# A change to a kernel

A Trainium2 kernel in raw Bass. Each change is traced through the code before it is run; then its result is given, and at the end why.

## The inputs

The reference program's inputs, by name, type and shape:

~~~text
L0_attn_x: float32 [8, 256, 128]
L0_attn_Wq: float32 [128, 128]
L0_attn_bq: float32 [128]
L0_attn_Wkd: float32 [128, 64]
L0_attn_bkd: float32 [64]
L0_attn_Wku: float32 [32, 256]
L0_attn_bku: float32 [256]
L0_attn_Wo: float32 [128, 128]
L0_attn_bo: float32 [128]
L0_ffn_shared_w1: float32 [512, 128]
L0_ffn_shared_b1: float32 [512]
L0_ffn_shared_w2: float32 [128, 512]
L0_ffn_shared_b2: float32 [128]
L0_ffn_router_w: float32 [8, 128]
L0_ffn_router_b: float32 [8]
L0_ffn_spec_w1: float32 [8, 512, 128]
L0_ffn_spec_b1: float32 [8, 512]
L0_ffn_spec_w2: float32 [8, 128, 512]
L0_ffn_spec_b2: float32 [8, 128]
L0_c: float32 [8, 128]
L0_wmod: float32 [128, 768]
L1_attn_alpha: float32 [1, 1, 128]
L1_attn_fc_w: float32 [128, 128]
L1_attn_fc_b: float32 [128]
L1_attn_fc_r_w: float32 [128, 128]
L1_attn_fc_r_b: float32 [128]
L1_attn_fc_i_w: float32 [128, 128]
L1_attn_fc_i_b: float32 [128]
L1_attn_fc_gate_w: float32 [128, 128]
L1_attn_fc_gate_b: float32 [128]
L1_attn_norm_w: float32 [128]
L1_attn_norm2_w: float32 [128]
L1_attn_mlp_gate_w: float32 [384, 128]
L1_attn_mlp_gate_b: float32 [384]
L1_attn_mlp_fc_w: float32 [384, 128]
L1_attn_mlp_fc_b: float32 [384]
L1_attn_out_w: float32 [128, 384]
L1_attn_out_b: float32 [128]
L1_ffn_Wg: float32 [128, 8]
L1_ffn_W1: float32 [8, 128, 256]
L1_ffn_W3: float32 [8, 128, 256]
L1_ffn_W2: float32 [8, 256, 128]
L1_c: float32 [8, 128]
L1_wmod: float32 [128, 768]
~~~

## The kernel

This version passes the check below. Parts that the changes do not touch are left out, as marked.

~~~python
import concourse.bass as bass
from concourse import mybir
from contextlib import ExitStack
TOK, D, BATCHES, SEQ = 2048, 128, 8, 256
BLK, NBLK = 512, 4
HEADS, HD, GROUPS = 16, 8, 4
UNITS = BATCHES * GROUPS
E0, F0 = 9, 512
E1, F1 = 8, 256
SCALE = HD ** -0.5
MASKED = -1e30
VECS = dict(bo=1, bq=4, q_sign=1, q_keep=1, k_keep=1, b1=4 * E0, pb=4, gb=3, fb=3,
            outb=1, alpha=1, norm=1, norm2=1, bkd=1, c=16, prio=8)
MATS = dict(wkd=64, wq=512, wo=512, router=8, wg=8, l1=4 * 128 + 3 * 384)
def columns(widths):
    at, out = 0, {}
    for name, width in widths.items():
        out[name] = at
        at += width
    return out, at
VAT, VN = columns(VECS)
MAT_AT, MN = columns(MATS)
def build(nc, xT, wmod, vecs, mats, kmats, rows, b2, w0, w1, comb0, comb1, outT):
    f32, r32, bf16 = mybir.dt.float32, mybir.dt.float32r, mybir.dt.bfloat16
    ALU, ACT, AX = mybir.AluOpType, mybir.ActivationFunctionType, mybir.AxisListType
    ctx = ExitStack()
    with ctx:
        def sb(name, shape, dt=f32):
            return ctx.enter_context(nc.sbuf_tensor(name, shape, dt))
        def sem(name):
            return ctx.enter_context(nc.semaphore(name))
        def f(ap):
            return ap.bitcast(f32)
        def blk(tile, t, n=BLK):
            return tile[:, t * n:(t + 1) * n]
        X = sb("X", [128, TOK])
        HN = sb("HN", [128, TOK])
        HH = sb("HH", [128, TOK], r32)
        HL = sb("HL", [128, TOK], r32)
        XC = sb("XC", [128, TOK])
        STAT = sb("STAT", [128, TOK])
        AR = sb("AR", [128, 17408])
        RA = sb("RA", [128, 8192], r32)
        WS = sb("WS", [128, 1024])
        WH = sb("WH", [128, 2, 1024], r32)
        WL = sb("WL", [128, 2, 1024], r32)
        V = sb("V", [128, VN])
        M = sb("M", [128, MN])
        LH = sb("LH", [128, MATS["l1"]], r32)
        LL = sb("LL", [128, MATS["l1"]], r32)
        KM = sb("KM", [65, 640])
        ROWS = sb("ROWS", [128, 136])
        B2 = sb("B2", [E0, 128])
        MOD = sb("MOD", [128, 2, 6, 8])
        MC = sb("MC", [128, 2, 2, 8])
        GS = sb("GS", [128, 2, 2, 8])
        GA = sb("GA", [128, 2, 2, 8])
        MG = sb("MG", [128, 2, 2, 8])
        BI = sb("BI", [128, 2, 4])
        SC = sb("SC", [128, 16])
        CON = sb("CON", [128, 4])
        OND = sb("OND", [128, 128])
        IDF = sb("IDF", [128, 128])
        IDB = sb("IDB", [128, 128], bf16)
        MQ = sb("MQ", [128, 256])
        MKK = sb("MKK", [128, 128], bf16)
        SP = sb("SP", [128, 4])
        PS = ctx.enter_context(nc.psum_tensor("PS", [128, 8, 512], f32))
        def vec(name, i=0):
            return V[:, VAT[name] + i:VAT[name] + i + 1]
        def mat(name, i=0, n=128):
            return M[:, MAT_AT[name] + i * n:MAT_AT[name] + (i + 1) * n]
        WMOD = AR[:, 0:1536]
        ON = AR[:, 0:8192].rearrange("p (g n) -> p g n", g=4)
        LAT = AR[0:65, 8192:10240]
        VALL = AR[:, 10240:12288].rearrange("p (i c) -> p i c", i=16)
        PR = AR[:, 12288:15360].rearrange("p (r j n) -> p r j n", r=2, j=4)
        VX = AR[:, 15360:17408].rearrange("p (b k n) -> p b k n", b=2, k=2)
        QKX = RA[:, 0:2048].rearrange("p (g k n) -> p g k n", g=4, k=2)
        QX, KX = QKX[:, :, 0, :], QKX[:, :, 1, :]
        QM = RA[:, 2048:2560].rearrange("p (r n) -> p r n", r=2)
        QKR = RA[:, 2560:3072].rearrange("p (k n) -> p k n", k=2)
        MASKED_S = STAT[:, 0:1024].rearrange("p (q j n) -> p q j n", q=2, j=2)
        QKT = sb("QKT", [128, 2, 256])
        KEPT = sb("KEPT", [128, 4])
        SIGNED = sb("SIGNED", [128, 4])
        NM = sb("NM", [128, 8])
        MP = sb("MP", [128, 2, 128], r32)
        OT = sb("OT", [128, 2, 256])
        SU = sb("SU", [128, 2, 256])
        G = AR[:, 0:2048].rearrange("p (c n) -> p c n", c=4)
        SG = AR[:, 2048:3072].rearrange("p (c n) -> p c n", c=2)
        YW = AR[:, 3072:4096].rearrange("p (r n) -> p r n", r=2)
        ACC = AR[:, 4096:6144]
        WB = AR[:, 6144:10240].rearrange("p (r n) -> p r n", r=2)
        CT = AR[:, 10240:12288]
        GH = RA[:, 0:4096].rearrange("p (r c n) -> p r c n", r=2, c=4)
        GL = RA[:, 4096:8192].rearrange("p (r c n) -> p r c n", r=2, c=4)
        R_, I_, GATE, HS, A_, SA = (AR[:, 2048 * i:2048 * (i + 1)] for i in range(6))
        H2 = AR[:, 12288:14336]
        GG = AR[:, 14336:15872].rearrange("p (c n) -> p c n", c=3)
        PF = AR[:, 15872:17408].rearrange("p (c n) -> p c n", c=3)
        RT = {n: AR[:, 12288 + 128 * i:12416 + 128 * i].rearrange("p (i e) -> p i e", e=8)
              for i, n in enumerate(("lg", "e", "k1", "k2", "e2", "w"))}
        RM = {n: sb("RM_" + n, [128, 16]) for n in ("m", "m1", "km1", "m2", "km2", "den")}
        COMB = sb("COMB", [128, 16, E0])
        in_x = [sem(f"in_x{t}") for t in range(NBLK)]
        in_vec, in_mod, in_mats, in_k, in_rows = map(sem, ("in_vec", "in_mod", "in_mats", "in_k", "in_rows"))
        const_done, ident_done, silu_done, mod_psum, mod_done, gate_done, sp_done = map(
            sem, ("const_done", "ident_done", "silu_done", "mod_psum", "mod_done", "gate_done", "sp_done"))
        mean_done, cen_done, sq_done, var_done, lnv_done, rstd_done, nrm_done, hn_done, hh_done, hl_done = map(
            sem, ("mean_done", "cen_done", "sq_done", "var_done", "lnv_done", "rstd_done", "nrm_done",
                  "hn_done", "hh_done", "hl_done"))
        x_upd, y_scaled = sem("x_upd"), sem("y_scaled")
        out_done = sem("out_done")
        kd_done, lat_done, v_psum, vall_done, ones_done = map(
            sem, ("kd_done", "lat_done", "v_psum", "vall_done", "ones_done"))
        (proj_done, qk_evac, qx_ready, s_done, max_done, mp_ready, mt_done, qm_ready, st_done,
         exp_done, pv_done, ot_done, su_done, ls_done, rsx_done, on_done, vx_ready, wo_done) = map(
            sem, ("proj_done", "qk_evac", "qx_ready", "s_done", "max_done", "mp_ready",
                  "mt_done", "qm_ready", "st_done", "exp_done", "pv_done", "ot_done", "su_done",
                  "ls_done", "rsx_done", "on_done", "vx_ready", "wo_done"))
        l1_split = sem("l1_split")
        x_part = sem("x_part")
        qk_bias = sem("qk_bias")
        bias_done = sem("bias_done")
        flipped = sem("flipped")
        latent_one = sem("latent_one")
        p1_psum, p1_done, a_done, sa_done, hsi_done, sqrt_done, s_ready, scan_done, hs2_mul, hs2_done = map(
            sem, ("p1_psum", "p1_done", "a_done", "sa_done", "hsi_done", "sqrt_done", "s_ready", "scan_done",
                  "hs2_mul", "hs2_done"))
        ln_done = sem("ln_done")
        mlp_psum, gg_done, pf_done, ph_done, pl_done, z_psum, z_done = map(
            sem, ("mlp_psum", "gg_done", "pf_done", "ph_done", "pl_done", "z_psum", "z_done"))
        def moe_sems(n):
            names = ("logits", "lg", "exps", "rstep", "comb", "combT", "ct", "stored", "b2_psum", "acc_init",
                     "gate_psum", "first_gates", "w_in", "split", "wb_in0", "wb_in1", "h", "act", "prod", "gh", "lo", "y", "ymul", "acc")
            return {k: sem(f"moe{n}_{k}") for k in names}
        moe = [moe_sems(0), moe_sems(1)]
        block = ctx.enter_context(nc.Block())
        def values_of(b0, kt, a, b):
            return VX[:, b0 % 2, kt, :].rearrange("p (h c) -> p h c", c=32)[:, :, a:b]
        def centred(k):
            return {0: 0, 1: 1, 2: 2, 5: 3}[k]
        turns = [(2, 0), (2, 1), (3, 0), (2, 2), (3, 1), (2, 3), (3, 2), (3, 3)]
        def norm_at(k, t):
            return 8 + turns.index((k, t)) if k in (2, 3) else 4 * k + t
        projected = [(p, t) for t in range(NBLK) for p in (0, 1, 3)] + [(2, t) for t in range(NBLK)]
        def evacuated(i):
            return sum(p != 3 for p, _ in projected[:i + 1])
        def mean_bank(k, t):
            return 4 + t if k == 2 else t
        def variance_bank(k, t):
            if k in (2, 3):
                return 4 + t
            return 6 + t % 2 if k == 4 else 4 + norm_at(k, t) % 2
        def split_at(k):
            return {1: 0, 3: 1, 4: 2, 5: 3}[k]
        @block.sync
        def _(sp):
            sp.dma_start(V[:, :], vecs).then_inc(in_vec, 16)
            for t in range(NBLK):
                sp.dma_start(blk(X, t), blk(xT, t)).then_inc(in_x[t], 16)
            sp.dma_start(WMOD, wmod).then_inc(in_mod, 16)
            sp.dma_start(KM[:, :], kmats).then_inc(in_k, 16)
            sp.dma_start(M[:, :], mats).then_inc(in_mats, 16)
            sp.dma_start(ROWS[:, :], rows).then_inc(in_rows, 16)
            sp.dma_start(B2[:, :], b2).then_inc(in_rows, 16)
            for n, (w, comb, ne, width) in enumerate(((w0, comb0, E0, 1024), (w1, comb1, E1, 768))):
                s = moe[n]
                for e in range(2):
                    if e == 1:
                        sp.wait_ge(s["split"], 2)
                    elif n == 1:
                        sp.wait_ge(moe[0]["split"], 2 * E0)
                    sp.dma_start(WS[:, 0:width], w[e, :, :]).then_inc(s["w_in"], 16)
                sp.wait_ge(s["ct"], 4)
                sp.dma_start(comb, CT[0:ne, :]).then_inc(s["stored"], 16)
                sp.wait_ge(s["stored"], 16)
                for e in range(n, 2):
                    sp.dma_start(WB[:, e, :], comb[e:e + 1, :].to_broadcast([128, TOK])).then_inc(s[f"wb_in{e}"], 16)
                def later(e, slot):
                    sp.wait_ge(s["split"], 2 * e)
                    sp.dma_start(WS[:, 0:width], w[bass.ds(e, 1), :, :].rearrange("a p n -> p (a n)")).then_inc(s["w_in"], 16)
                    sp.wait_ge(s["ymul"], (4 if n == 0 else 8) * (e - 1))
                    sp.dma_start(WB[:, slot, :], comb[bass.ds(e, 1), :].to_broadcast([128, TOK])).then_inc(s[f"wb_in{slot}"], 16)
                with sp.Fori(0, 3) as it:
                    for u in range(2):
                        later(2 * it + 2 + u, u)
                if ne == 9:
                    later(8, 0)
            for t in range(NBLK):
                sp.wait_ge(x_upd, 4 * 3 + t + 1)
                sp.dma_start(blk(outT, t), blk(X, t)).then_inc(out_done, 16)
            sp.wait_ge(out_done, 16 * NBLK)
        @block.gpsimd
        def _(gp):
            gp.memset(CON[:, 0:1], 1e-5).then_inc(const_done, 1)
            gp.memset(CON[:, 1:2], 1e-6).then_inc(const_done, 1)
            gp.memset(CON[:, 2:3], 1.0).then_inc(const_done, 1)
            gp.memset(OND[:, :], 1.0 / D).then_inc(const_done, 1)
            for m in (IDF, IDB, MQ, MKK, MP):
                gp.memset(f(m[:]) if m is MP else m[:], 0.0).then_inc(ident_done, 1)
            gp.wait_ge(ident_done, 5)
            for m in (IDF, IDB):
                gp.affine_select(out=m[:, :], in_=m[:, :], compare_op=ALU.not_equal, fill=1.0, base=0,
                                 pattern=[[-1, 128]], channel_multiplier=1).then_inc(ident_done, 1)
            gp.affine_select(out=MQ[:, 128:256], in_=MQ[:, 128:256], compare_op=ALU.is_ge, fill=MASKED, base=0,
                             pattern=[[-1, 128]], channel_multiplier=1).then_inc(ident_done, 1)
            gp.affine_select(out=MKK[:, :], in_=MKK[:, :], compare_op=ALU.is_ge, fill=MASKED, base=0,
                             pattern=[[1, 128]], channel_multiplier=-1).then_inc(ident_done, 1)
            for b0 in range(2):
                gp.memset(VX[:, b0, :, :], 0.0).then_inc(ones_done, 1)
            gp.wait_ge(ones_done, 2)
            for b0 in range(2):
                for kt in range(2):
                    gp.memset(values_of(b0, kt, 16, 24), 1.0).then_inc(ones_done, 1)
            gp.wait_ge(in_k, 16)
            km = KM[:, 0:512].rearrange("p (h r c) -> p h r c", r=4, c=8)
            gp.tensor_scalar(km[:, :, 0:2, :], km[:, :, 0:2, :], -1.0, 0.0, ALU.mult, ALU.add).then_inc(flipped, 1)
            gp.tensor_scalar(km[:, :, 3, :], km[:, :, 3, :], -1.0, 0.0, ALU.mult, ALU.add).then_inc(flipped, 1)
            gp.wait_ge(in_mats, 16)
            qm = M[:, MAT_AT["wq"]:MAT_AT["wq"] + 512].rearrange("p (h r c) -> p h r c", r=4, c=8)
            gp.tensor_scalar(qm[:, :, 0, :], qm[:, :, 0, :], -1.0, 0.0, ALU.mult, ALU.add).then_inc(flipped, 1)
            gp.tensor_scalar(qm[:, :, 2:4, :], qm[:, :, 2:4, :], -1.0, 0.0, ALU.mult, ALU.add).then_inc(flipped, 1)
            lm = M[:, MAT_AT["l1"]:MAT_AT["l1"] + MATS["l1"]]
            gp.tensor_scalar(LH[:, :], lm, 1.0, 0.0, ALU.mult, ALU.add).then_inc(l1_split, 1)
            gp.wait_ge(l1_split, 1)
            gp.tensor_tensor(out=LL[:, :], in0=lm, in1=f(LH[:, :]), op=ALU.subtract).then_inc(l1_split, 1)
            def split_weights(n, e, slot, width):
                s = moe[n]
                gp.tensor_scalar(WH[:, slot, 0:width], WS[:, 0:width], 1.0, 0.0, ALU.mult, ALU.add)\
                  .then_inc(s["split"], 1)
                gp.wait_ge(s["split"], 2 * e + 1)
                gp.tensor_tensor(out=WL[:, slot, 0:width], in0=WS[:, 0:width], in1=f(WH[:, slot, 0:width]),
                                 op=ALU.subtract).then_inc(s["split"], 1)
            def split_hidden(k, src, t):
                if k in (3, 4):
                    gp.wait_ge(nrm_done, norm_at(k, t) + 1)
                else:
                    gp.wait_ge(hn_done, 8 * centred(k) + 2 * t + 2)
                gp.tensor_scalar(blk(HH, t), blk(src, t), 1.0, 0.0, ALU.mult, ALU.add).then_inc(hh_done, 1)
            def experts(n, ne, width):
                s = moe[n]
                def acc(m, t, e=None):
                    gp.wait_ge(s["ymul"], m + 1)
                    if e is not None:
                        gp.wait_ge(s["w_in"], 16 * (e + 1))
                        gp.wait_ge(s["y"], m + 3)
                    if not isinstance(m, int) or m > 0:
                        gp.wait_ge(s["acc"], m)
                    gp.tensor_tensor(out=blk(ACC, t), in0=blk(ACC, t), in1=YW[:, t % 2, :], op=ALU.add)\
                      .then_inc(s["acc"], 1)
                gp.wait_ge(s["acc_init"], 4)
                for m in range(8):
                    acc(m, m % 4, 2 + m // 4 if m % 4 == 1 else None)
                    if m % 4 == 1:
                        split_weights(n, 2 + m // 4, m // 4, width)
                with gp.Fori(1, 3) as it:
                    for u in range(8):
                        acc(8 * it + u, u % 4, 2 * it + 2 + u // 4 if u % 4 == 1 else None)
                        if u % 4 == 1:
                            split_weights(n, 2 * it + 2 + u // 4, u // 4, width)
                for m in range(24, 32):
                    acc(m, m % 4, 8 if m == 25 and ne == 9 else None)
                    if m == 25 and ne == 9:
                        split_weights(n, 8, 0, width)
            def join(n):
                gp.wait_ge(qk_evac, 4 * n + 4)
                if n >= 4:
                    gp.wait_ge(st_done, 2 * n - 6)
                gp.tensor_tensor(out=QKX[:, n % 4, :, :], in0=QKT[:, :, :], in1=f(QKR), op=ALU.subtract)\
                  .then_inc(qx_ready, 2)
            for n in range(3):
                join(n)
            for n in range(UNITS):
                if n + 3 < UNITS:
                    join(n + 3)
            gp.wait_ge(moe[0]["w_in"], 16)
            split_weights(0, 0, 0, 1024)
            for t in range(NBLK):
                split_hidden(1, HN, t)
            for c in range(4):
                gp.wait_ge(moe[0]["act"], 2 * (c + 1))
                gp.tensor_tensor(out=GL[:, 0, c, :], in0=G[:, c, :], in1=f(GH[:, 0, c, :]), op=ALU.subtract)\
                  .then_inc(moe[0]["lo"], 1)
            gp.wait_ge(moe[0]["w_in"], 32)
            split_weights(0, 1, 1, 1024)
            experts(0, E0, 1024)
            gp.wait_ge(moe[0]["y"], 4 * E0)
            for e in range(2):
                gp.wait_ge(moe[1]["w_in"], 16 * (e + 1))
                split_weights(1, e, e, 768)
            for t in range(NBLK):
                split_hidden(3, XC, t)
            for t in range(NBLK):
                split_hidden(4, XC, t)
            for t in range(NBLK):
                for c in range(3):
                    i = 3 * t + c
                    gp.wait_ge(pf_done, i + 1)
                    if t >= 2:
                        gp.wait_ge(z_psum, t - 1)
                    gp.tensor_scalar(GH[:, t % 2, c, :], PF[:, c, :], 1.0, 0.0, ALU.mult, ALU.add)\
                      .then_inc(ph_done, 1)
            for t in range(NBLK):
                split_hidden(5, HN, t)
        @block.scalar
        def _(act):
            def square(k, src, t):
                if k in (0, 1, 2, 5):
                    act.wait_ge(cen_done, 4 * centred(k) + t + 1)
                elif k == 3:
                    act.wait_ge(hn_done, 16 + 2 * t + 2)
                else:
                    act.wait_ge(hs2_done, t + 1)
                if k > 0:
                    act.wait_ge(nrm_done, norm_at(k - 1, t) + 1)
                act.activation(blk(STAT, t), blk(src, t), ACT.Square).then_inc(sq_done, 1)
            def inverse(k, t):
                eps = CON[:, 1:2] if k in (3, 4) else CON[:, 0:1]
                at = norm_at(k, t)
                act.wait_ge(var_done, at + 1)
                act.activation(blk(STAT, t), PS[:, variance_bank(k, t), :], ACT.Ln, bias=eps).then_inc(lnv_done, 1)
                act.wait_ge(lnv_done, at + 1)
                act.activation(blk(STAT, t), blk(STAT, t), ACT.Exp, scale=-0.5).then_inc(rstd_done, 1)
            def norm_stats(k, src):
                act.preload_act_table_set("natural_log_exp_and_others")
                for t in range(NBLK):
                    square(k, src, t)
                    if t > 0:
                        inverse(k, t - 1)
                inverse(k, NBLK - 1)
            def router_exp(n):
                s = moe[n]
                act.wait_ge(s["lg"], 3)
                act.activation(RT["e"][:, :, :], RT["lg"][:, :, :], ACT.Exp).then_inc(s["exps"], 1)
            act.wait_ge(in_vec, 16)
            act.activation(SC[:, :], V[:, VAT["c"]:VAT["c"] + 16], ACT.Silu).then_inc(silu_done, 1)
            norm_stats(0, XC)
            act.activation(SP[:, 0:1], vec("alpha"), ACT.Abs).then_inc(sp_done, 1)
            act.wait_ge(sp_done, 1)
            act.activation(SP[:, 1:2], SP[:, 0:1], ACT.Exp, scale=-1.0).then_inc(sp_done, 1)
            act.wait_ge(sp_done, 2)
            act.wait_ge(const_done, 4)
            act.activation(SP[:, 2:3], SP[:, 1:2], ACT.Ln, bias=CON[:, 2:3]).then_inc(sp_done, 1)
            for t in range(NBLK):
                act.wait_ge(kd_done, t + 1)
                act.activation(LAT[0:64, t * BLK:(t + 1) * BLK], PS[0:64, t, :], ACT.Gelu, bias=vec("bkd")[0:64, :])\
                   .then_inc(lat_done, 1)
            def evac_proj(n, g):
                if isinstance(n, int) and n == 0:
                    act.wait_ge(qk_bias, 2)
                act.wait_ge(proj_done, n + 1)
                if not (isinstance(n, int) and n == 0):
                    act.wait_ge(qx_ready, 2 * n)
                act.activation(QKT[:, 0, :], PS[:, 6, 0:256], ACT.Identity,
                               bias=KEPT[:, g:g + 1], scale=vec("q_keep")).then_inc(qk_evac, 1)
                act.activation(QKR[:, 0, :], PS[:, 6, 0:256], ACT.Identity,
                               bias=SIGNED[:, g:g + 1]).then_inc(qk_evac, 1)
                act.activation(QKT[:, 1, :], PS[:, 6, 256:512], ACT.Copy, scale=vec("k_keep")).then_inc(qk_evac, 1)
                act.activation(QKR[:, 1, :], PS[:, 6, 256:512], ACT.Copy).then_inc(qk_evac, 1)
            def exps(n, n0):
                for h in range(2):
                    act.wait_ge(st_done, 2 * n + h + 1)
                    if n0 >= 2:
                        act.wait_ge(pv_done, n - 1)
                    act.activation(PR[:, n0 % 2, 2 * h:2 * h + 2, :], PS[:, 2 + 2 * h:4 + 2 * h, 0:384],
                                   ACT.Exp, scale=SCALE).then_inc(exp_done, 1)
            def evac_out(n, n0):
                act.wait_ge(pv_done, n + 1)
                if n0 >= 2:
                    act.wait_ge(on_done, n - 1)
                act.activation(OT[:, n0 % 2, :], PS[:, 7, 0:256], ACT.Copy).then_inc(ot_done, 1)
            def recip(n, n0):
                act.wait_ge(su_done, n + 1)
                act.activation(SU[:, n0 % 2, :], SU[:, n0 % 2, :], ACT.Ln).then_inc(ls_done, 1)
                act.wait_ge(ls_done, n + 1)
                act.activation(SU[:, n0 % 2, :], SU[:, n0 % 2, :], ACT.Exp, scale=-1.0).then_inc(rsx_done, 1)
            def step(n0, it=0):
                n = n0 + 8 * it
                if n0 >= 2:
                    evac_out(n - 2, n0 - 2)
                exps(n, n0)
                if n0 + 3 < UNITS:
                    evac_proj(n + 3, (n0 + 3) % 4)
                if n0 >= 2:
                    recip(n - 2, n0 - 2)
            act.preload_act_table_set("natural_log_exp_and_others")
            evac_proj(0, 0)
            evac_proj(1, 1)
            evac_proj(2, 2)
            for n in range(4):
                step(n)
            with act.Fori(0, 3) as it:
                for u in range(8):
                    step(4 + u, it)
            for n in range(28, UNITS):
                step(n)
            evac_out(30, 30)
            recip(30, 30)
            square(1, XC, 0)
            square(1, XC, 1)
            evac_out(31, 31)
            recip(31, 31)
            inverse(1, 0)
            square(1, XC, 2)
            inverse(1, 1)
            inverse(1, 2)
            square(1, XC, 3)
            inverse(1, 3)
            router_exp(0)
            s = moe[0]
            def gelus(m, m0, e):
                for c in range(4):
                    act.wait_ge(s["h"], 4 * m + c + 1)
                    if m0 >= 1:
                        act.wait_ge(s["lo"], 4 * m - 4 + c + 1)
                    if m0 >= 2:
                        act.wait_ge(s["y"], m - 1)
                    if m0 % 4 == 0 and c == 0:
                        act.wait_ge(bias_done, e + 1)
                    bias = BI[:, m0 // 4 % 2, c:c + 1]
                    act.activation(G[:, c, :], PS[:, c, :], ACT.Gelu_apprx_tanh, bias=bias).then_inc(s["act"], 1)
                    act.activation(GH[:, m0 % 2, c, :], PS[:, c, :], ACT.Gelu_apprx_tanh, bias=bias)\
                       .then_inc(s["act"], 1)
                    if m0 % 4 == 3 and c == 0 and m0 < 35:
                        act.activation(BI[:, (m0 // 4 + 1) % 2, :], V[:, bass.ds(VAT["b1"] + 4 * e + 4, 4)],
                                       ACT.Copy).then_inc(bias_done, 1)
            act.activation(BI[:, 0, :], V[:, VAT["b1"]:VAT["b1"] + 4], ACT.Copy).then_inc(bias_done, 1)
            for m in range(8):
                gelus(m, m, m // 4)
            with act.Fori(1, 4) as it:
                for u in range(8):
                    gelus(8 * it + u, 8 + u, 2 * it + u // 4)
            for m in range(32, 36):
                gelus(m, m, 8)
            square(2, XC, 0)
            act.preload_act_table_set("natural_log_exp_and_others")
            square(2, XC, 1)
            inverse(2, 0)
            inverse(2, 1)
            square(3, HN, 0)
            square(2, XC, 2)
            inverse(3, 0)
            square(3, HN, 1)
            inverse(2, 2)
            square(2, XC, 3)
            inverse(3, 1)
            inverse(2, 3)
            for t in (2, 3):
                square(3, HN, t)
                inverse(3, t)
            for i, (p, t) in enumerate(projected):
                if p == 3:
                    continue
                act.wait_ge(p1_psum, i + 1)
                func = (ACT.Sigmoid, ACT.Sigmoid, ACT.Gelu)[p]
                act.activation(blk((R_, I_, GATE)[p], t), PS[:, i % 8, :], func, bias=vec("pb", p))\
                   .then_inc(p1_done, 1)
            act.preload_act_table_set("natural_log_exp_and_others")
            act.wait_ge(sp_done, 5)
            for t in range(NBLK):
                act.wait_ge(p1_done, evacuated(projected.index((0, t))))
                act.activation(blk(A_, t), blk(R_, t), ACT.Exp, scale=SP[:, 3:4]).then_inc(a_done, 1)
            def root(t):
                act.wait_ge(sa_done, 2 * t + 2)
                act.activation(blk(SA, t), blk(SA, t), ACT.Ln).then_inc(ln_done, 1)
                act.wait_ge(ln_done, t + 1)
                act.activation(blk(SA, t), blk(SA, t), ACT.Exp, scale=0.5).then_inc(sqrt_done, 1)
            root(0)
            root(1)
            square(4, H2, 0)
            root(2)
            inverse(4, 0)
            square(4, H2, 1)
            root(3)
            inverse(4, 1)
            for t in (2, 3):
                square(4, H2, t)
                inverse(4, t)
            act.preload_act_table_set("gelu_and_others")
            for t in range(NBLK):
                for c in range(3):
                    i = 3 * t + c
                    act.wait_ge(mlp_psum, i + 1)
                    if t >= 1:
                        act.wait_ge(pf_done, i - 2)
                    act.activation(GG[:, c, :], PS[:, c, :], ACT.Gelu, bias=vec("gb", c)).then_inc(gg_done, 1)
            act.preload_act_table_set("natural_log_exp_and_others")
            square(5, XC, 0)
            square(5, XC, 1)
            inverse(5, 0)
            square(5, XC, 2)
            inverse(5, 1)
            square(5, XC, 3)
            inverse(5, 2)
            inverse(5, 3)
            router_exp(1)
            s1 = moe[1]
            def silu(m, c):
                act.wait_ge(s1["h"], 2 * m + c + 1)
                if m >= 1:
                    act.wait_ge(s1["prod"], 2 * m - 2 + c + 1)
                act.activation(SG[:, c, :], PS[:, c, :], ACT.Silu).then_inc(s1["act"], 1)
            def upper1(m, c):
                act.wait_ge(s1["ymul"], 2 * m + c + 1)
                if m >= 2:
                    act.wait_ge(s1["y"], m - 1)
                act.activation(GH[:, m % 2, c, :], G[:, c, :], ACT.Copy).then_inc(s1["gh"], 1)
            def upper_weights1(e):
                act.wait_ge(s1["w_in"], 16 * (e + 1))
                act.wait_ge(s1["y"], 4 * e - 4)
                act.activation(WH[:, e % 2, 0:768], WS[:, 0:768], ACT.Copy).then_inc(s1["split"], 1)
            def copy_gates(t):
                act.wait_ge(s1["gate_psum"], t + 1)
                act.activation(WB[:, 0, t * BLK:(t + 1) * BLK], PS[:, 4 + t, :], ACT.Copy)                   .then_inc(s1["first_gates"], 1)
            def copy_rows(t):
                act.wait_ge(s1["combT"], t + 1)
                act.activation(CT[0:E1, t * BLK:(t + 1) * BLK], PS[0:E1, 6 + t % 2, :], ACT.Copy)                   .then_inc(s1["ct"], 1)
            silu(0, 0)
            for m in range(4 * E1):
                silu(m, 1)
                if m == 0:
                    copy_gates(0)
                    copy_rows(0)
                    copy_gates(1)
                upper1(m, 0)
                if m == 0:
                    copy_rows(1)
                if m + 1 < 4 * E1:
                    silu(m + 1, 0)
                if m < 2:
                    (copy_rows, copy_gates)[m](2)
                upper1(m, 1)
                if m < 2:
                    (copy_rows, copy_gates)[m](3)
                if m % 4 == 1 and 4 <= m < 4 * E1 - 4:
                    upper_weights1(m // 4 + 1)
        @block.vector
        def _(dve):
            def centre(k, t):
                dve.wait_ge(mean_done, 4 * centred(k) + t + 1)
                dve.tensor_tensor(out=blk(XC, t), in0=blk(X, t), in1=PS[:, mean_bank(k, t), :], op=ALU.subtract)\
                   .then_inc(cen_done, 1)
            def normalise(k, t):
                layer, which = k // 2 if k < 5 else 1, {0: 0, 1: 1, 2: 0, 5: 1}[k]
                dve.wait_ge(rstd_done, norm_at(k, t) + 1)
                dve.tensor_tensor(out=blk(HN, t), in0=blk(XC, t), in1=blk(STAT, t), op=ALU.mult)\
                   .then_inc(nrm_done, 1)
                dve.wait_ge(nrm_done, norm_at(k, t) + 1)
                for b in (2 * t, 2 * t + 1):
                    dve.tensor_scalar(blk(HN, b, SEQ), blk(HN, b, SEQ), MC[:, layer, which, b:b + 1],
                                      MOD[:, layer, 3 * which, b:b + 1], ALU.mult, ALU.add)\
                       .then_inc(hn_done, 1)
            def rms(k, src, weight, t):
                dve.wait_ge(rstd_done, norm_at(k, t) + 1)
                dve.scalar_tensor_tensor(out=blk(XC, t), in0=blk(src, t), scalar=vec(weight),
                                         in1=blk(STAT, t), op0=ALU.mult, op1=ALU.mult)\
                   .then_inc(nrm_done, 1)
            def rest(k, src, t):
                dve.wait_ge(hh_done, 4 * split_at(k) + t + 1)
                dve.tensor_tensor(out=blk(HL, t), in0=blk(src, t), in1=f(blk(HH, t)), op=ALU.subtract)\
                   .then_inc(hl_done, 1)
            def residual_acc(n, s, ne, t):
                dve.wait_ge(s["acc"], 4 * ne - 3 + t)
                for b in (2 * t, 2 * t + 1):
                    ins = dve.scalar_tensor_tensor(out=blk(X, b, SEQ), in0=blk(ACC, b, SEQ),
                                                   scalar=MG[:, n, 1, b:b + 1], in1=blk(X, b, SEQ),
                                                   op0=ALU.mult, op1=ALU.add)
                ins.then_inc(x_upd, 1)
            def residual_experts(t):
                dve.wait_ge(moe[0]["acc"], 4 * E0 - 7 + t)
                for b in (2 * t, 2 * t + 1):
                    ins = dve.scalar_tensor_tensor(out=blk(X, b, SEQ), in0=blk(ACC, b, SEQ),
                                                   scalar=MG[:, 0, 1, b:b + 1], in1=blk(X, b, SEQ),
                                                   op0=ALU.mult, op1=ALU.add)
                ins.then_inc(x_part, 1)
            def residual_shared(t):
                dve.wait_ge(x_part, t + 1)
                dve.wait_ge(moe[0]["y"], 4 * E0 - 3 + t)
                for b in (2 * t, 2 * t + 1):
                    ins = dve.scalar_tensor_tensor(out=blk(X, b, SEQ), in0=PS[:, 4 + t, (b % 2) * SEQ:(b % 2 + 1) * SEQ],
                                                   scalar=MG[:, 0, 1, b:b + 1], in1=blk(X, b, SEQ),
                                                   op0=ALU.mult, op1=ALU.add)
                ins.then_inc(x_upd, 1)
            def route(n, ne):
                s = moe[n]
                count = [0]
                lg, e, k1, k2, e2, w = (RT[k][:, :, :] for k in ("lg", "e", "k1", "k2", "e2", "w"))
                m, m1, km1, m2, km2, den = (RM[k][:, :] for k in ("m", "m1", "km1", "m2", "km2", "den"))
                prio = V[:, VAT["prio"]:VAT["prio"] + 8].unsqueeze(1).to_broadcast([128, 16, 8])
                def each(x):
                    return x.unsqueeze(2).to_broadcast([128, 16, 8])
                def link(ins, name="rstep"):
                    count[0] += name == "rstep"
                    ins.then_inc(s[name], 1)
                    if name == "rstep":
                        dve.wait_ge(s[name], count[0])
                dve.wait_ge(s["logits"], 1)
                lp = PS[:, 7, 0:128].rearrange("p (i e) -> p i e", e=8)
                if n == 0:
                    rb = ROWS[:, 128:136].unsqueeze(1).to_broadcast([128, 16, 8])
# ... lines 604 to 630 left out
            def moe_scale(s, m, m0, pair):
                slot = m0 // 4 % 2
                dve.wait_ge(s["y"], m + 1)
                dve.wait_ge(s[f"wb_in{slot}"], 16 * (pair + 1))
                if m0 >= 2:
                    dve.wait_ge(s["acc"], m - 1)
                t = m0 % 4
                dve.tensor_tensor(out=YW[:, m0 % 2, :], in0=PS[:, 4 + m0 % 4, :],
                                  in1=WB[:, slot, t * BLK:(t + 1) * BLK], op=ALU.mult).then_inc(s["ymul"], 1)
            dve.memset(LAT[64:65, :], 1.0).then_inc(latent_one, 1)
            dve.wait_ge(in_vec, 16)
            for t in range(NBLK):
                centre(0, t)
            dve.wait_ge(mod_psum, 1)
# ... lines 645 to 657 left out
            dve.scalar_tensor_tensor(out=MG[:, :, :, :].rearrange("p l w b -> p (l w b)"),
                                     in0=GS[:, :, :, :].rearrange("p l w b -> p (l w b)"), scalar=-1.0,
                                     in1=GA[:, :, :, :].rearrange("p l w b -> p (l w b)"),
                                     op0=ALU.add, op1=ALU.mult).then_inc(gate_done, 1)
            for t in range(NBLK):
                normalise(0, t)
            def all_values(j):
                dve.wait_ge(v_psum, j + 1)
                dve.tensor_tensor(out=VALL[:, 4 * j:4 * j + 4, :],
                                  in0=PS[:, 2 + j, :].rearrange("p (i c) -> p i c", i=4),
                                  in1=ROWS[:, 0:128].unsqueeze(1).to_broadcast([128, 4, 128]), op=ALU.add)\
                   .then_inc(vall_done, 1)
            nmv = NM[:, :].rearrange("p (q j) -> p q j", q=2)
            def maxima(n, n0, h):
                dve.wait_ge(s_done, 2 * n + h + 1)
                if h == 0 and n0 >= 1:
                    dve.wait_ge(mp_ready, 2 * n)
                for q, (first, width) in enumerate(((0, 128), (128, 256))):
                    for j in range(2):
                        mm = dve.tensor_tensor_reduce(
                            out=MASKED_S[:, q, j, 0:width], in0=PS[:, j, first:first + width], in1=MQ[:, 256 - width:256],
                            scale=-1.0, scalar=-MASKED, op0=ALU.add, op1=ALU.min,
                            accum_out=NM[:, 4 * q + 2 * h + j:4 * q + 2 * h + j + 1])
                    mm.then_inc(max_done, 1)
            def spread_max(n, n0):
                dve.wait_ge(max_done, 4 * n + 4)
                if n0 >= 1:
                    dve.wait_ge(mt_done, n)
                dve.tensor_copy(MP[:, :, 24::32], nmv).then_inc(mp_ready, 1)
                dve.wait_ge(mp_ready, 2 * n + 1)
                dve.tensor_tensor(out=f(MP[:, :, 25::32]), in0=nmv, in1=f(MP[:, :, 24::32]),
                                  op=ALU.subtract).then_inc(mp_ready, 1)
            def with_max(n, n0):
                dve.wait_ge(mt_done, n + 1)
                if n0 >= 2:
                    dve.wait_ge(st_done, 2 * n - 2)
                dve.tensor_tensor(out=QM[:, n0 % 2, :], in0=f(QX[:, n0 % 4, :]), in1=PS[:, 7, 256:512], op=ALU.add)\
                   .then_inc(qm_ready, 1)
            def spread_sum(n, n0):
                if n0 == 0:
                    dve.wait_ge(ot_done, n + 1)
                dve.stream_shuffle(SU[:, n0 % 2, :], OT[:, n0 % 2, :], [16] * 32).then_inc(su_done, 1)
            def divide(n, n0, it):
                dve.wait_ge(rsx_done, n + 1)
                if n0 + 1 < UNITS:
                    dve.wait_ge(ot_done, n + 2)
                if n0 >= 1:
                    dve.wait_ge(on_done, n)
                dve.tensor_tensor(out=ON[:, n0 % 4, bass.ds((2 * it + n0 // 4) * SEQ, SEQ)],
                                  in0=OT[:, n0 % 2, :], in1=SU[:, n0 % 2, :], op=ALU.mult).then_inc(on_done, 1)
            def place_values(b, b0):
                for kt in range(2):
                    own = VALL[:, bass.ds(2 * b + kt, 1), :].rearrange("p a (h c) -> p (a h) c", c=8)
                    dve.tensor_copy(values_of(b0, kt, 0, 8), own).then_inc(vx_ready, 1)
            def attended(t):
                dve.wait_ge(wo_done, t + 1)
                for b in (2 * t, 2 * t + 1):
                    dve.tensor_scalar(blk(XC, b, SEQ), PS[:, 6, (b % 2) * SEQ:(b % 2 + 1) * SEQ], vec("bo"),
                                      MG[:, 0, 0, b:b + 1], ALU.add, ALU.mult).then_inc(y_scaled, 1)
                dve.wait_ge(y_scaled, 2 * t + 2)
                dve.tensor_tensor(out=blk(X, t), in0=blk(X, t), in1=blk(XC, t), op=ALU.add).then_inc(x_upd, 1)
# ... lines 719 to 772 left out
            normalise(1, 2)
            rest(1, HN, 0)
            rest(1, HN, 1)
            centre(1, 3)
            rest(1, HN, 2)
            normalise(1, 3)
            rest(1, HN, 3)
            route(0, E0)
            s = moe[0]
            for t in range(NBLK):
                dve.wait_ge(s["combT"], t + 1)
                dve.tensor_copy(CT[0:E0, t * BLK:(t + 1) * BLK], PS[0:E0, 6 + t % 2, :]).then_inc(s["ct"], 1)
            def bias_sum(t):
                dve.wait_ge(s["b2_psum"], t + 1)
                dve.tensor_copy(blk(ACC, t), PS[:, 6 + t % 2, :]).then_inc(s["acc_init"], 1)
            def lower0(m, m0, between=None):
                for c in range(4):
                    if between:
                        between[c]()
                    dve.wait_ge(s["act"], 2 * (4 * m + c + 1))
                    if m0 >= 2:
                        dve.wait_ge(s["y"], m - 1)
                    dve.tensor_tensor(out=GL[:, m0 % 2, c, :], in0=G[:, c, :], in1=f(GH[:, m0 % 2, c, :]),
                                      op=ALU.subtract).then_inc(s["lo"], 1)
            dve.wait_ge(s["lo"], 4)
            lower0(1, 1)
            for t in range(NBLK):
                bias_sum(t)
            lower0(2, 2)
# ... lines 802 to 823 left out
            centre(2, 3)
            rms(3, HN, "norm", 0)
            normalise(2, 2)
            rest(3, XC, 0)
            rms(3, HN, "norm", 1)
            normalise(2, 3)
            rest(3, XC, 1)
            rms(3, HN, "norm", 2)
            rest(3, XC, 2)
            rms(3, HN, "norm", 3)
            rest(3, XC, 3)
            for t in range(NBLK):
                i = projected.index((3, t))
                dve.wait_ge(p1_psum, i + 1)
# ... lines 838 to 840 left out
            def one_less_square(t):
                dve.wait_ge(a_done, t + 1)
                dve.scalar_tensor_tensor(out=blk(SA, t), in0=blk(A_, t), scalar=-1.0, in1=blk(A_, t),
                                         op0=ALU.mult, op1=ALU.mult).then_inc(sa_done, 1)
                dve.wait_ge(sa_done, 2 * t + 1)
                dve.tensor_scalar(blk(SA, t), blk(SA, t), 1.0, 1e-37, ALU.add, ALU.max).then_inc(sa_done, 1)
            def recurrence(t):
# ... lines 848 to 857 left out
                dve.wait_ge(hs2_mul, t + 1)
                dve.tensor_tensor(out=blk(H2, t), in0=blk(H2, t), in1=blk(HN, t), op=ALU.add).then_inc(hs2_done, 1)
            one_less_square(0)
            one_less_square(1)
# ... lines 862 to 888 left out
            def mlp_out(t):
                dve.wait_ge(z_psum, t + 1)
                dve.scalar_tensor_tensor(out=blk(XC, t), in0=PS[:, 6 + t % 2, :], scalar=vec("outb"),
                                         in1=blk(H2, t), op0=ALU.add, op1=ALU.add).then_inc(z_done, 1)
                dve.wait_ge(z_done, t + 1)
                for b in (2 * t, 2 * t + 1):
                    ins = dve.scalar_tensor_tensor(out=blk(X, b, SEQ), in0=blk(XC, b, SEQ),
                                                   scalar=MG[:, 1, 0, b:b + 1], in1=blk(X, b, SEQ),
                                                   op0=ALU.mult, op1=ALU.add)
                ins.then_inc(x_upd, 1)
# ... lines 899 to 908 left out
            normalise(5, 1)
            rest(5, HN, 0)
            normalise(5, 2)
            rest(5, HN, 1)
            normalise(5, 3)
            rest(5, HN, 2)
            rest(5, HN, 3)
            route(1, E1)
            s1 = moe[1]
            def product1(m, c):
                dve.wait_ge(s1["act"], 2 * m + c + 1)
                if m >= 1:
                    dve.wait_ge(s1["lo"], 2 * m - 2 + c + 1)
                dve.tensor_tensor(out=G[:, c, :], in0=PS[:, 2 + c, :], in1=SG[:, c, :], op=ALU.mult)\
                   .then_inc(s1["prod"], 1)
            def weigh1(m, c):
                e, t = m // 4, m % 4
                if e == 0:
                    dve.wait_ge(s1["first_gates"], t + 1)
                elif t == 0 and c == 0:
                    dve.wait_ge(s1[f"wb_in{e % 2}"], 16 * ((e + 1) // 2))
                dve.wait_ge(s1["prod"], 2 * m + c + 1)
                dve.tensor_tensor(out=G[:, c, :], in0=G[:, c, :], in1=WB[:, e % 2, t * BLK:(t + 1) * BLK],
                                  op=ALU.mult).then_inc(s1["ymul"], 1)
            def lower1(m, c):
                dve.wait_ge(s1["gh"], 2 * m + c + 1)
                if m >= 2:
                    dve.wait_ge(s1["y"], m - 1)
                dve.tensor_tensor(out=GL[:, m % 2, c, :], in0=G[:, c, :], in1=f(GH[:, m % 2, c, :]),
                                  op=ALU.subtract).then_inc(s1["lo"], 1)
            def lower_weights1(e):
                dve.wait_ge(s1["split"], 2 * e + 1)
                dve.tensor_tensor(out=WL[:, e % 2, 0:768], in0=WS[:, 0:768], in1=f(WH[:, e % 2, 0:768]),
                                  op=ALU.subtract).then_inc(s1["split"], 1)
            product1(0, 0)
            weigh1(0, 0)
            for m in range(4 * E1):
# ... lines 946 to 953 left out
                if m + 1 < 4 * E1:
                    weigh1(m + 1, 0)
            for t in range(NBLK):
                dve.wait_ge(s1["y"], 4 * E1 - 3 + t)
                for b in (2 * t, 2 * t + 1):
# ... lines 959 to 963 left out
        def _(pe):
            def three(out, wh, wl, xh, xl, first, last):
                pe.matmul(out, wh, xh, start=first, stop=False)
                pe.matmul(out, wl, xh, start=False, stop=False)
                return pe.matmul(out, wh, xl, start=False, stop=last)
            def mean(k, t):
                if k == 0:
                    pe.wait_ge(in_x[t], 16)
                else:
                    pe.wait_ge(x_upd, 4 * centred(k) + t - 3)
                if k == 1 and t == 0:
                    pe.wait_ge(max_done, 4 * UNITS)
                elif k == 1 and t == 2:
                    pe.wait_ge(exp_done, 2 * UNITS - 1)
                pe.matmul(PS[:, mean_bank(k, t), :], OND[:, :], blk(X, t), start=True, stop=True).then_inc(mean_done, 1)
# ... lines 979 to 991 left out
            def router(n, t):
                name = ("router", "wg")[n]
                pe.wait_ge(hn_done, 8 * centred((1, 5)[n]) + 2 * t + 2)
                for i in range(4 * t, 4 * t + 4):
                    mm = pe.matmul(PS[:, 7, 8 * i:8 * i + 8], HN[:, 128 * i:128 * i + 128], mat(name, 0, 8),
                                   start=True, stop=True)
                if t == 3:
                    mm.then_inc(moe[n]["logits"], 1)
            def route_out(n, ne, t):
                s = moe[n]
                if t == 0:
                    pe.wait_ge(s["comb"], 2 if ne == 9 else 1)
                if t >= 2:
                    pe.wait_ge(s["ct"], t - 1)
                for i in range(4 * t, 4 * t + 4):
                    mm = pe.transpose(PS[0:ne, 6 + t % 2, 128 * (i % 4):128 * (i % 4) + 128], COMB[:, i, 0:ne],
                                      IDF[:, :])
                mm.then_inc(s["combT"], 1)
            pe.wait_ge(const_done, 4)
            for _ in range(7):
                pe.matmul(PS[:, 7, 0:128], OND[:, :], OND[:, :], start=True, stop=True)
            for t in range(NBLK):
                mean(0, t)
            variance(0, 0)
# ... lines 1016 to 1026 left out
            pe.wait_ge(in_mats, 16)
            for t in range(NBLK):
                pe.wait_ge(hn_done, 2 * t + 2)
                pe.matmul(PS[0:64, t, :], mat("wkd", 0, 64), blk(HN, t), start=True, stop=True)\
                  .then_inc(kd_done, 1)
            def project(n, n0, it):
                g, cols = n0 % 4, bass.ds((2 * it + n0 // 4) * SEQ, SEQ)
                if n0 >= 1:
                    pe.wait_ge(qk_evac, 4 * n)
                pe.matmul(PS[:, 6, 0:256], mat("wq", g), HN[:, cols], start=True, stop=True)
                pe.matmul(PS[:, 6, 256:512], KM[:, 128 * g:128 * g + 128], LAT[:, cols], start=True, stop=True)\
                  .then_inc(proj_done, 1)
            def diagonal(bank):
                return PS[:, bank, :].rearrange("p (a b) -> p a b", b=256)[:, :, 0:128]
            def mask(m):
                return m[:, :].unsqueeze(1).to_broadcast([128, 2, 128])
# ... lines 1043 to 1085 left out
            def out_proj(t):
                pe.wait_ge(on_done, 8 * t + 8)
                if t == 0:
                    pe.wait_ge(qk_evac, 4 * UNITS)
                else:
                    pe.wait_ge(y_scaled, 2 * t)
                for g in range(4):
                    mm = pe.matmul(PS[:, 6, :], mat("wo", g), ON[:, g, t * BLK:(t + 1) * BLK],
                                   start=(g == 0), stop=(g == 3))
                mm.then_inc(wo_done, 1)
            def maxima_t(n, n0):
                pe.wait_ge(mp_ready, 2 * n + 2)
                if n0 >= 3:
                    pe.wait_ge(ot_done, n - 2)
                for q in range(2):
                    mm = pe.transpose(PS[:, 7, 256 + 128 * q:384 + 128 * q], f(MP[:, q, :]), IDF[:, :])
                mm.then_inc(mt_done, 1)
# ... lines 1103 to 1118 left out
            def keep_clock(count, bank=7):
                for _ in range(count):
                    pe.matmul(PS[:, bank, :], LH[:, 0:128], LH[:, 0:512], start=True, stop=True)
# ... lines 1122 to 1171 left out
            def bias_out(t):
                pe.wait_ge(s["ct"], 4)
                if t >= 2:
                    pe.wait_ge(s["acc_init"], t - 1)
                pe.matmul(PS[:, 6 + t % 2, :], B2[:, :], CT[0:E0, t * BLK:(t + 1) * BLK], start=True, stop=True)\
                  .then_inc(s["b2_psum"], 1)
            def hidden0(m, m0, c):
                slot, t = m0 // 4 % 2, m0 % 4
                w = slice(128 * c, 128 * c + 128)
                if m0 >= 1:
                    pe.wait_ge(s["act"], 2 * (4 * m - 3 + c))
                three(PS[:, c, :], WH[:, slot, w], WL[:, slot, w], blk(HH, t), blk(HL, t), True, True)\
                    .then_inc(s["h"], 1)
# ... lines 1185 to 1196 left out
            def step0(m, m0, e_next, ahead=True, between=None):
                if ahead and m0 % 4 == 3:
                    pe.wait_ge(s["split"], 2 * e_next + 2)
                for c in range(4):
                    if ahead:
                        hidden0(m + 1, m0 + 1, c)
                    output0(m, m0, c)
                    if between:
                        between(c)
            def routes_between(c):
                if c == 1 or c == 2:
                    route_out(0, E0, 2 * c - 2)
                    route_out(0, E0, 2 * c - 1)
            def biases_between(c):
                bias_out(c)
            pe.wait_ge(hl_done, 4)
            pe.wait_ge(s["split"], 2)
            for c in range(4):
                hidden0(0, 0, c)
# ... lines 1216 to 1224 left out
            def mean_between(c):
                if c == 2:
                    mean(2, 0)
            def means_between(c):
                if c == 1:
                    mean(2, 1)
                elif c == 3:
                    variance(2, 0)
                    mean(2, 2)
# ... lines 1234 to 1238 left out
            def projections(first, end):
                for i in range(first, end):
                    p, t = projected[i]
                    w = slice(128 * p, 128 * p + 128)
                    pe.wait_ge(hl_done, 4 + t + 1)
                    if i >= 8:
                        pe.wait_ge(p1_done, evacuated(i - 8))
                        if projected[i - 8][0] == 3:
                            pe.wait_ge(hsi_done, projected[i - 8][1] + 1)
                    three(PS[:, i % 8, :], LH[:, w], LL[:, w], blk(HH, t), blk(HL, t), True, True)\
                        .then_inc(p1_psum, 1)
# ... lines 1250 to 1273 left out
            def mlp_output(t):
                if t >= 2:
                    pe.wait_ge(z_done, t - 1)
                else:
                    pe.wait_ge(lnv_done, 20)
                for c in range(3):
                    pe.wait_ge(pl_done, 3 * t + c + 1)
                    w = slice(1280 + 128 * c, 1408 + 128 * c)
                    mm = three(PS[:, 6 + t % 2, :], LH[:, w], LL[:, w], GH[:, t % 2, c, :], GL[:, t % 2, c, :],
                               c == 0, c == 2)
                mm.then_inc(z_psum, 1)
# ... lines 1285 to 1303 left out
            def hidden1(m, c):
                slot, t = m // 4 % 2, m % 4
                if t == 0 and c == 0:
                    pe.wait_ge(s1["split"], 2 * (m // 4) + 2)
                if m >= 1:
                    pe.wait_ge(s1["act"], 2 * m - 1 + c)
# ... lines 1310 to 1315 left out
            def first_gates(t):
                if t >= 2:
                    pe.wait_ge(s1["ct"], t + 1)
                else:
                    pe.wait_ge(s1["comb"], 1)
                for i in range(4 * t, 4 * t + 4):
                    mm = pe.matmul(PS[:, 4 + t, 128 * (i % 4):128 * (i % 4) + 128],
                                   COMB[:, i, 0:1].to_broadcast([128, 128]), IDF[:, :], start=True, stop=True)
                mm.then_inc(s1["gate_psum"], 1)
# ... lines 1325 to 1335 left out
            pe.wait_ge(hl_done, 16)
            pe.wait_ge(s1["split"], 2)
            for c in range(2):
                hidden1(0, c)
# ... lines 1340 to 1353 left out
def layouts(inputs):
# ... lines 1355 to 1357 left out
    def heads(v, parts):
        v = v.reshape(v.shape[:-1] + (4, 4, 1, 8))
        out = np.zeros(v.shape[:-2] + (4, 8), f4)
        out[..., :parts, :] = v
        return out.reshape(out.shape[:-4] + (4, 128))
    vecs = np.zeros((128, VN), f4)
    def put(name, v):
        v = v.reshape(v.shape[0], -1)
        vecs[:v.shape[0], VAT[name]:VAT[name] + v.shape[1]] = v
# ... lines 1367 to 1386 left out
    put("prio", np.tile(np.arange(8, 0, -1, dtype=f4), (128, 1)))
# ... lines 1388 to 1402 left out
    return dict(
# ... lines 1404 to 1408 left out
        rows=np.tile(rows, (128, 1)),
# ... lines 1410 to 1413 left out
def kernel(**inputs):
# ... lines 1415 to 1419 left out
    for name, value in layouts(inputs).items():
        value = np.ascontiguousarray(value)
        arrays[f"in_{name}"] = value
        args.append(nc.dram_tensor(f"in_{name}", value.shape, mybir.dt.from_np(value.dtype),
                                   kind="ExternalInput").ap())
    for n, ne in enumerate((E0, E1)):
        args.append(nc.dram_tensor(f"comb_{n}", (ne, TOK), mybir.dt.float32, kind="Internal").ap())
    args.append(nc.dram_tensor("out_xT", (D, TOK), mybir.dt.float32, kind="ExternalOutput").ap())
# ... lines 1428 to 1431 left out
~~~

## The check

Each version is built for the chip and then run in the instruction-level simulator with its race detector on. The run must end, and the outputs must be finite and agree with the reference within bounds. A version can fail by a data race, a semaphore race, a deadlock, NaN or inf, wrong values, a read of memory that it has not written, or a refusal by the build. The simulator fills memory that was never written with NaN and refuses most reads of bytes that still belong to an earlier tile.

## Change 1, to the kernel above

~~~diff
--- before.py
+++ after.py
@@ -188,7 +188,8 @@
                     for u in range(2):
                         later(2 * it + 2 + u, u)
                 if ne == 9:
-                    later(8, 0)
+                    sp.wait_ge(s["split"], 16)
+                    sp.dma_start(WS[:, 0:width], w[8, :, :]).then_inc(s["w_in"], 16)
             for t in range(NBLK):
                 sp.wait_ge(x_upd, 4 * 3 + t + 1)
                 sp.dma_start(blk(outT, t), blk(X, t)).then_inc(out_done, 16)
@@ -288,11 +289,11 @@
             split_weights(0, 1, 1, 1024)
             experts(0, E0, 1024)
             gp.wait_ge(moe[0]["y"], 4 * E0)
+            for t in range(NBLK):
+                split_hidden(3, XC, t)
             for e in range(2):
                 gp.wait_ge(moe[1]["w_in"], 16 * (e + 1))
                 split_weights(1, e, e, 768)
-            for t in range(NBLK):
-                split_hidden(3, XC, t)
             for t in range(NBLK):
                 split_hidden(4, XC, t)
             for t in range(NBLK):
@@ -447,10 +448,11 @@
             inverse(2, 2)
             square(2, XC, 3)
             inverse(3, 1)
+            square(3, HN, 2)
             inverse(2, 3)
-            for t in (2, 3):
-                square(3, HN, t)
-                inverse(3, t)
+            inverse(3, 2)
+            square(3, HN, 3)
+            inverse(3, 3)
             for i, (p, t) in enumerate(projected):
                 if p == 3:
                     continue
~~~

### Trace

1. Hunks in order.
 - Sync: `later(8, 0)` becomes `sp.wait_ge(s["split"], 16)` plus a load of `w[8]` into `WS` (`w_in`). Gone are the `ymul` wait and the load of `comb[8]` into `WB[:, 0, :]` with its `wb_in0` increment.
 - GpSimd: the four `split_hidden(3, XC, t)` (write `HH`, increment `hh_done`) move ahead of the two `split_weights(1, e, e, 768)` (`WH`, `WL`, `moe[1]["split"]`).
 - Scalar: `square(3, HN, 2)` (`STAT` block 2, `sq_done`) moves ahead of `inverse(2, 3)`.

2. Does the new load match the old? `later(8, 0)` waits for `split` at 2*8 = 16, and so does the new line. Experts 0 to 7 give two increments each, the last pair from trip it=2, e=2*2+2+1=7, so 16 means `WS` is free. `w[8, :, :]` has the form of the earlier `w[e, :, :]`. The increment takes `w_in` to 16*9 = 144, which `acc(25, 1, 8)` waits for before `split_weights(0, 8, 0, 1024)`. The value is met.

3. Does anything read expert 8's row from `WB`? `experts` accumulates m = 0 to 31 only, so `acc` ends at 32, which agrees with `residual_experts` (4*9-7+3 = 32). Expert 8's output goes through `residual_shared`, which reads `PS[:, 4 + t, ...]` directly, scaled by `MG`, with no `WB`. For experts 0 to 7, `moe_scale` needs `wb_in0` at most 16*4 = 64, given by experts 0, 2, 4, 6. No printed wait asks for 80. The calls of `moe_scale` lie partly in lines left out and are not guessed at.

4. Removed wait `ymul >= 28`: it guarded the overwriting of `WB` slot 0, which no longer happens. The next sync work is the wait `moe[0]["split"]` >= 18, then `w1[0]` into `WS`; 18 is reached only after expert 8's split read `WS`. That wait covers its own buffer.

5. Did the dropped transfer take part in an ordering? `WB` slot 0 is `AR[:, 6144:8192]`, the same bytes as `HS`. With that transfer kept, starting the layer-1 chain sooner could put its write against `HS`. With it gone, the remaining `WB` loads of that phase (slot 0 to expert 6, slot 1 to expert 7) are each waited for by `moe_scale`. The question disappears with the transfer.

6. GpSimd order: may `split_hidden(3)` write `HH` now? The line above it is still `gp.wait_ge(moe[0]["y"], 4 * E0)` = 36, so all expert matmuls reading `HH`, `WH`, `WL` are done. Each call waits for `nrm_done` at `norm_at(3, t) + 1`: 11, 13, 15, 16. `hh_done` still gets 4 from k=1 and then this group, as `rest(3)` expects (4*1+t+1).

7. Could the new order deadlock? `split_hidden(3)` needs `rms(3)`, which needs `rstd_done`, statistics and `X`; none of the printed lines in that chain waits for `moe[1]["split"]`. The sync engine only stands at `s["split"], 2` of layer 1 until the splits follow, and `hidden1(0, 0)` waits for that count much later. `WS` holds `w1[0]` undisturbed meanwhile. No cycle appears.

8. Scalar order by hand: `square(2,3)`, `inverse(3,1)`, `square(3,2)`, `inverse(2,3)`, `inverse(3,2)`, `square(3,3)`, `inverse(3,3)`. The squares alone keep the sequence of `turns`, so (3,2) is still the 15th `sq_done`; the inverses also keep theirs, (2,3) at 13 and (3,2) at 14.

9. `square(3, HN, 2)` waits for `hn_done` 16+4+2 = 22 and `nrm_done` `norm_at(2,2)+1` = 12. Vector issues `centre(2,3)`, `rms(3,0)`, `normalise(2,2)` before `rest(3,0)` and `normalise(2,3)`. `normalise(2,2)` needs `rstd_done` 12, from `inverse(2,2)`, already earlier on Scalar. So 22 and 12 arrive without `inverse(2,3)`. Overwriting `STAT` block 2 is safe: `nrm_done` 12 proves that `normalise(2,2)` finished reading it.

10. PSUM: `variance(3,2)` may now run earlier, into bank 4+2 = 6. Its former reader, the Ln of `inverse(2,2)`, finished before (`lnv_done` 12 is waited for). `inverse(2,3)` reads bank 7. The Trainium skill's PSUM page makes a collision depend on the same bank and quadrant; these are different banks. The order inside `variance` and the projection calls is partly left out; `inverse(3,2)` and `inverse(3,3)` keep their relative places.

11. Weighing: no operand changes kind, all counts hold, and the dropped load has no printed reader. The riskiest new access is the earlier write of `STAT` block 2, closed by `act.wait_ge(nrm_done, norm_at(k - 1, t) + 1)` at 12. The remaining doubt is an unseen wait on the dropped `wb_in0` increment. The forecast is a pass.

Verdict before the run: it passes the check (chance of passing: 87 in 100).

### Result

The version passed the check. It also gave the right result on a Trainium2 chip.

## Why change 1 passed

A near version failed with a data race:

~~~text
RaceCondition: Single-core race (core 0)
WRITE(AR) without proper synchronization with prior op WRITE(AR) that updates moe0_wb_in0 to 80, but this WRITE only waited on moe0_wb_in0 >= 64. The prior op is SDMA packets on HWDGE queue of SP (qSPDynamicHW) engines 0,1,2,3,4,5,6,7,8,9,10,11,12,13,14,15 (#28 on engine 0).
Prior Instruction I-120 :  SP DMACopy wait:S[moe0_ymul]>=28 out=[dt.float32@AR_set+6144:[[17408, 128], [1, 2048]]] in=[dt.float32@comb_0_set+16384:[[0, 128], [1, 2048]]] queue=qSPDynamicHW mode=Copy oob_is_err=True cce_op=AluOpType.bypass single_packet=False ant_dge_precooked=True  update:S[moe0_wb_in0]+=16
[cut]
~~~

From that version to this one:

~~~diff
--- before.py
+++ after.py
@@ -189,5 +189,6 @@
                         later(2 * it + 2 + u, u)
                 if ne == 9:
-                    later(8, 0)
+                    sp.wait_ge(s["split"], 16)
+                    sp.dma_start(WS[:, 0:width], w[8, :, :]).then_inc(s["w_in"], 16)
             for t in range(NBLK):
                 sp.wait_ge(x_upd, 4 * 3 + t + 1)
~~~

The easiest place to break was `WB[:, 0, :]`, that is `AR[:, 6144:8192]`, exactly the bytes of `HS` in layer 1. The near version still calls `later(8, 0)`: after `moe0_ymul` >= 28 it loads `comb[8]` there and raises `moe0_wb_in0` to 80. Nothing uses that row: `acc` stops at 32, and `moe_scale` asks for at most 16*4 = 64. The message reports just that, an AR write that had waited only for 64. It does not name the second writer; a layer-1 write of `HS` is likely.

The starting kernel holds the same load, yet passes. There GpSimd waited for `moe[1]["w_in"]` before `split_hidden(3, XC, t)`. Those weights are issued later from SP, over the same 16 engines, and the skill's DMA page states that a semaphore increment lands only after that engine's earlier writes. So `HH`, the projections and what follows were likely ordered behind the load. The moved loop drops that wait from the chain.

The passing version keeps only `sp.dma_start(WS[:, 0:width], w[8, :, :])`. With no write to slot 0 left unawaited, the pair is gone. The deciding rule, that an unawaited DMA write needs an order before the next write, comes from the message.

The trace in hindsight. The forecast was right. Step 5 decided it: it found that slot 0 and `HS` share bytes and that the kept transfer could meet the sooner layer-1 chain. It did not name what had likely protected the starting kernel, the `moe[1]["w_in"]` wait before `split_hidden(3, XC, t)`.

Step 11 is false in "The riskiest new access is the earlier write of `STAT` block 2": the near run shows that it was the later write into AR over the bytes that the load fills from 6144 (likely that of `HS`), safe because the unread load is gone. The other counts hold: 16, 144, 32, 64, 28, 18, 36, 22 and 12.

Steps 3 and 10 touch left-out lines and say so. The pass settles the doubt over an unseen wait on the dropped increment: nothing hung for want of 80.

To carry over. When work is moved ahead of a DMA wait, look for earlier DMAs from the same queue that nothing else awaits: that wait may have been all that ordered their writes before a later reuse of the bytes.
